# A change to a kernel

A Trainium2 kernel in raw Bass. Each change is traced through the code before it is run; then its result is given, and at the end why.

## The inputs

From the reference program:

~~~python
kernel_name = 'mk_gnn_preln_d4_gnn_r8_f8f24a'
~~~

The reference program's inputs, by name, type and shape:

~~~text
x: float32 [6250, 64]
src: int32 [206250]
dst: int32 [206250]
edge_attr_5: float32 [206250, 5]
edge_attr_64: float32 [206250, 64]
edge_weight: float32 [206250]
L0_gnn_W1: float32 [64, 64]
L0_gnn_b1: float32 [64]
L0_gnn_W2: float32 [64, 64]
L0_gnn_b2: float32 [64]
L0_gnn_W3: float32 [64, 64]
L0_gnn_b3: float32 [64]
L1_gnn_W1: float32 [64, 64]
L1_gnn_b1: float32 [64]
L1_gnn_W2: float32 [64, 64]
L1_gnn_b2: float32 [64]
L2_gnn_Wh: float32 [64, 64]
L2_gnn_bh: float32 [64]
L2_gnn_Wm: float32 [64, 64]
L2_gnn_bm: float32 [64]
L2_gnn_We: float32 [192, 64]
L2_gnn_be: float32 [64]
L2_gnn_Wl: float32 [64, 64]
L2_gnn_r1_W1: float32 [64, 64]
L2_gnn_r1_b1: float32 [64]
L2_gnn_r1_W2: float32 [64, 64]
L2_gnn_r1_b2: float32 [64]
L2_gnn_r2_W1: float32 [64, 64]
L2_gnn_r2_b1: float32 [64]
L2_gnn_r2_W2: float32 [64, 64]
L2_gnn_r2_b2: float32 [64]
L2_gnn_r3_W1: float32 [64, 64]
L2_gnn_r3_b1: float32 [64]
L2_gnn_r3_W2: float32 [64, 64]
L2_gnn_r3_b2: float32 [64]
L3_gnn_W_lin: float32 [64, 128]
L3_gnn_b_lin: float32 [128]
L3_gnn_W_edge: float32 [5, 128]
L3_gnn_b_edge: float32 [128]
L3_gnn_att: float32 [1, 2, 128]
L3_gnn_bias: float32 [64]
~~~

## The kernel

This version passes the check below. Parts that the changes do not touch are left out, as marked.

~~~python
from contextlib import ExitStack
import concourse.bass as bass
from concourse import mybir
F32 = mybir.dt.float32
BF16 = mybir.dt.bfloat16
F16 = mybir.dt.float16
I32 = mybir.dt.int32
ALU = mybir.AluOpType
ACT = mybir.ActivationFunctionType
AX = mybir.AxisListType
P = 128
D = 64
# ... lines 13 to 15 left out
NP = NH * P
# ... lines 17 to 20 left out
CE = NB * BC
# ... lines 22 to 25 left out
TT = -(-TMAX // (4 * U)) * 4 * U
# ... lines 27 to 34 left out
OFF = 4
SPLIT = 8
TA = 4 * P
FA, FB = 8, 12
SLICE = P // SPLIT
PARTS3 = 4
SLICE3 = P // PARTS3
LAG = 8
MASK = -1e25
RD = 2
NB5 = 5
HEADS = 2
LN_EPS = 1e-5
SLOPE = 0.2
BIG = 1e30
# ... lines 50 to 55 stand in the diff
KA = D + 1 + NB5
TQ = TT // 4
PAIRS = U // 2
HI_BITS = 6
assert FA < FB and 4 * U * (FB + 1) <= TA < TT and NG % 4 == 0
assert NG % 8 == 0 and NH <= 1 << HI_BITS and PAIRS * HI_BITS <= 24 and TQ <= 512
PW = HEADS * D + 2 * HEADS
TAIL = HEADS * (NB5 + 1)
MS, ND = 256, 512
NBS, NBD = -(-NP // MS), -(-NP // ND)
SD = NBD
NBLK = NBS * SD + SD + 1
BLK = MS // P * ND
PAD_NODE = 6400
W = 8
TRIO = 3 * W
# ... lines 72 to 74 left out
BITS = 32
# ... lines 76 to 82 left out
assert CE % (4 * TRIO) == 0 and N <= PAD_NODE < 1 << 13 and PAD_NODE // P >= NH and PAD_NODE // MS == NBS
assert PUT_LOOPS == 2 * HALF + 1 and 0 <= H_REST < GROUPS
PART = 5
# ... lines 86 to 88 left out
LASTSUB = (NP - FULL * ND) // P
DUOS = FULL // 2
assert LASTSUB == 1 and NH == 2 * NBS - 1
assert NBS == PART * 5 and FULL % 4 == 0 and PARTS % 4 == 0
# ... lines 93 to 99 left out
assert PARTS % SLOTS16 == 0 and MAIN % 2 == 0 and len(ROUNDS) < PART and NBD == 2 * DUOS + 1 and E // (EXACT + 1) < P
TR_L2, TR_MEAN, TR_BACK, TR_ATT, TR_TAIL = 4, 5, 6, 7, 8
EV_PQ, EV_ATT, EV_TAIL = 5, 7, 8
# ... lines 103 to 109 left out
def build(nc, a, out):
    ctx = ExitStack()
    with ctx:
        def sb(name, shape, dt=F32):
            return ctx.enter_context(nc.sbuf_tensor(name, shape, dt))
# ... lines 115 to 121 left out
        q_table = [nc.dram_tensor(f"q_table{k}", (NP, D), F32).ap() for k in range(2)]
        lo_row = nc.dram_tensor("lo_row", (TT, P), BF16).ap()
        h_table = nc.dram_tensor("h_table", (NP, HW), F32).ap()
# ... lines 125 to 127 left out
        ident = sb("ident", [P, P])
# ... lines 129 to 134 left out
        arena = sb("arena", [P, 12 * CE + TT])
        col = lambda n, dt=F32: arena[:, n * CE:(n + 1) * CE].bitcast(dt)
        hi_f = [col(4), col(2)]
        lo_f = [col(5), col(3)]
        key_i = [col(1, I32), col(0, I32)]
        key_a = col(6, I32)
        tmp_i = col(11, I32)
        bit_i = col(10, I32)
        mask = col(8, I32)
        scan = col(9)
        zeros = col(10)
        pos_f = col(11)
        hi_scratch = arena[0:1, 11 * CE:11 * CE + TT]
        tile_ge = arena[:, 9 * CE:9 * CE + TT]
        full_slot = [arena[:, r * PART * BLK:(r + 1) * PART * BLK] for r in range(SLOTS32)]
        half_slot = [arena[:, r * PART * BLK // 2:(r + 1) * PART * BLK // 2].bitcast(F16) for r in (2, 3, 4, 5, 0, 1, 6, 7)]
# ... lines 151 to 157 stand in the diff
        oht = [edge[:, o4 + n * U * P:o4 + (n + 1) * U * P] for n in range(2)]
        o4 += 2 * U * P
        lo_bc = [edge[:, o4 + n * U * P // 2:o4 + (n + 1) * U * P // 2].bitcast(BF16) for n in range(4)]
        assert o4 + 2 * U * P <= 12 * CE + TT - 2 * NP
        acc_a = arena[:, 0:NH * LA]
        aend = NH * LA
        proj = arena[:, aend:aend + NH * PW].rearrange("p (h w) -> p h w", w=PW)
        gat8 = [arena[:, aend + n * U * HW:aend + (n + 1) * U * HW].rearrange("p (u w) -> p u w", u=U) for n in range(8)]
        aend += 8 * U * HW
        assert NH * PW <= 8 * U * HW
        masked = arena[:, aend:aend + 2 * U * P]
        aend += 2 * U * P
        wrow = [arena[:, aend + n * U * LA:aend + (n + 1) * U * LA].rearrange("p (u h w) -> p u h w", u=U, h=HEADS) for n in range(2)]
        aend += 2 * U * LA
        rec_flat = arena[:, aend:aend + 8 * U * 10].rearrange("p (t r) -> p t r", r=10)
        rec8 = [arena[:, aend + n * U * 10:aend + (n + 1) * U * 10].rearrange("p (u r) -> p u r", u=U) for n in range(8)]
        aend += 8 * U * 10
        ai_tab = arena[:, aend:aend + NH * HEADS]
        aend += NH * HEADS
        assert aend <= 12 * CE + TT
# ... lines 178 to 191 left out
        assert TX * RD <= 2 * CE + CE // 2
# ... lines 193 to 216 left out
        h_wide = sb("h_wide", [D, 2 * CH * P])
# ... lines 218 to 230 left out
        hist16 = arena[:, 8 * CE:8 * CE + 512 + U * P].bitcast(BF16)
# ... lines 232 to 240 left out
        halves = lambda t, n: t[n * D:(n + 1) * D]
# ... lines 242 to 259 left out
        assert 2 * ND + P + OHB * P // 2 <= 2 * U * P
# ... lines 261 to 272 left out
        pen10 = h_flat[:, 0:NG * 10]
        pen_sb = h_flat[0:1, 0:NG * 10].rearrange("o (g h a) -> o g h a", h=HEADS, a=5)
        pen_eq = acc_flat[0:1, 0:NG * PAIRS]
        lo_l3 = [gat_flat[:, n * U * P // 2:(n + 1) * U * P // 2].bitcast(BF16) for n in range(4)]
        oht_l3 = [onehot_t[:], pay[:].rearrange("p q u r -> p (q u r)")[:, 0:U * P]]
        tails = h_flat[:, 0:NH * TAIL].rearrange("p (h w) -> p h w", w=TAIL)
        same = [ctx.enter_context(nc.psum_tensor(f"same{n}", [P, W * P], F32)) for n in range(2)]
        bank = [same[n // 2][:, n % 2 * 512:(n % 2 + 1) * 512] for n in range(4)]
        bank += [ctx.enter_context(nc.psum_tensor(f"bank{n}", [P, 512], F32)) for n in range(4, 8)]
        w_conv = [sb(f"w_conv{k}", [2 * D, D]) for k in range(5)]
        b_conv = [sb(f"b_conv{k}", [2 * D, 1]) for k in range(5)]
        CONVS = ["L0_gnn_W1", "L0_gnn_W2", "L0_gnn_W3", "L1_gnn_W1", "L1_gnn_W2"]
        MLPS = ["h", "r1_1", "r1_2", "m", "r2_1", "r2_2", "r3_1", "r3_2"]
        mlp_name = {"h": ("Wh", "bh"), "m": ("Wm", "bm")}
# ... lines 287 to 295 stand in the diff
        o5, o6 = 2 * HEADS * D, (2 + NB5) * HEADS * D
        att_bc = hs_flat[:, 0:o5].rearrange("p (h t d) -> p h t d", h=HEADS, t=2)
        we5_bc = hs_flat[:, o5:o6].rearrange("p (k h d) -> p k h d", k=NB5, h=HEADS)
        be5_bc = hs_flat[:, o6:o6 + HEADS * D].rearrange("p (h d) -> p h d", h=HEADS)
        w5 = sb("w5", [P, HEADS, NB5])
        c0 = sb("c0", [P, HEADS])
        w_tail = sb("w_tail", [2 * NB5 + 2, D])
        bias_bc = sb("bias_bc", [P, D])
        rden = sb("rden", [P, NH, HEADS])
        s_const = sem("s_const")
        s_key = sem("s_key")
        s_x0 = sem("s_x0")
        s_x = sem("s_x")
        s_w = sem("s_w")
# ... lines 310 to 362 left out
        n_cp = sem("n_cp")
# ... lines 364 to 366 left out
        f_mm = sem("f_mm")
        f_act = sem("f_act")
        f_res = sem("f_res")
# ... lines 370 to 400 left out
        t_b = sem("t_b")
        t_bt = sem("t_bt")
        t_cb = sem("t_cb")
        t_abs = sem("t_abs")
        t_rel = sem("t_rel")
        t_m = sem("t_m")
        t_ai = sem("t_ai")
        t_nt = sem("t_nt")
        t_mm = sem("t_mm")
        t_s = sem("t_s")
        t_ex = sem("t_ex")
        t_w = sem("t_w")
        t_oh = sem("t_oh")
        t_out = sem("t_out")
# ... lines 415 to 421 stand in the diff
            eng.wait_ge(s, value)
            eng.sem_inc(s_passed, 1)
        def live(i, n):
            return not isinstance(i, int) or 0 <= i * 8 + n < NG
        def eights(eng, body):
            for n in range(-8, 8):
                body(0, n)
            with loop(eng, 1, NG // 8 - 1, long=eng.engine == nc.vector.engine) as i:
                for n in range(8):
                    body(i, n)
            for n in range(8):
                body(NG // 8 - 1, n)
        def nth(i, n, lag=LAG):
            return i * 8 + (n + 1 + lag)
# ... lines 436 to 441 left out
        def conv_groups(k, duo, part):
            at = (k * DUOS + duo) * PART + part
# ... lines 444 to 446 left out
            return range(upto(at), upto(at + 1))
# ... lines 448 to 451 left out
        def _(sp):
            for key, name in ((1, "src"), (0, "dst")):
# ... lines 454 to 458 left out
            rows_of = [a[name + "_t"] for name in ("src", "dst")]
            def load_rows(i, j, r):
                for b in range(3):
                    at = bass.ds(i * (2 * TRIO * P) + (j * TRIO + b * W) * P, W * P)
                    for n in range(2):
                        sp.dma_start(rows_i[r][b * BITS + n * 16:b * BITS + n * 16 + 13, :],
                                     rows_of[n][:, at].to_broadcast([13, W * P])).then_inc(s_rows[r], 16)
# ... lines 466 to 552 left out
                sp.dma_start(lo_row[0:TA].rearrange("(b t) e -> t b e", t=P), lo_sb[:, 0:TA // P, :]).then_inc(d_lo, 16)
                sp.wait_ge(d_lo, 16)
            def store_other_digits():
                full = TT // P
                sp.wait_ge(a_lot, 4)
                sp.dma_start(lo_row[TA:full * P].rearrange("(b t) e -> t b e", t=P), lo_sb[:, TA // P:full, :]).then_inc(d_lo, 16)
                sp.dma_start(lo_row[full * P:TT], lo_sb[0:TT - full * P, full, :]).then_inc(d_lo, 16)
                sp.wait_ge(d_lo, 48)
            lo_rows = lo_row.rearrange("(g u) e -> g (u e)", u=U)
            def load_edges(k, i, n):
                for q in range(SPLIT):
                    ps = slice(q * SLICE, (q + 1) * SLICE)
                    sp.dma_start(pay4[n][ps], rec[ps, bass.ds(i * (4 * U) + n * U, U), :]).then_inc(l_pay[n], 16)
                for q in range(SPLIT):
                    ps = slice(q * SLICE, (q + 1) * SLICE)
# ... lines 568 to 574 stand in the diff
                    load_edges(k, 0, n)
                def more(first, end):
                    with loop(sp, first, end) as i:
                        for n in range(4):
                            sp.wait_ge(l_msg, i * 4 + (k * NG + n - 3 + OFF))
                            sp.wait_ge(l_oht, i * 4 + (k * NG + n - 3 + OFF))
                            load_edges(k, i, n)
                if k:
                    more(1, NG // 4)
                else:
                    more(1, FB)
                    store_other_digits()
                    more(FB, NG // 4)
            store_table(EV_PQ, q_table[0], acc[:])
            store_first_digits()
            load_all_edges(0)
            store_table(EV_PQ + 1, q_table[1], acc[:])
# ... lines 592 to 595 left out
            def parts_of(load, landed):
                for q in range(PARTS3):
                    load(slice(q * SLICE3, (q + 1) * SLICE3)).then_inc(landed, 16)
            def scores(i, n):
                if n % 2 == 0 and live(i, n + 6):
                    at = (n + 6) % 8
                    hold(sp, t_w, nth(i, n - 1))
                    parts_of(lambda ps: sp.dma_start(rec_flat[ps, at * U:(at + 2) * U, :],
                                                     rec[ps, bass.ds(i * (8 * U) + (n + 6) * U, 2 * U), 0:10]), t_rec[at // 2])
# ... lines 605 to 622 left out
        def _(pool):
            nc.gpsimd.memset(ident[:], 0.0).then_inc(s_const, 1)
# ... lines 625 to 639 left out
            nc.gpsimd.affine_select(out=ident[:], in_=ident[:], compare_op=ALU.not_equal, fill=1.0,
# ... lines 641 to 701 left out
            def gathers(table, rows, landed, n):
                for u in range(U):
                    nc.gpsimd.indirect_dma_start(
                        rows[n][:, u, :], None, table,
# ... lines 706 to 721 left out
                score_rows(0, n)
            with loop(pool, 1, NG // 8) as i:
                for n in range(8):
                    score_rows(i, n)
        @block.scalar
        def _(act):
            def load(dst, src):
                act.dma_start(dst, src).then_inc(s_w, 16)
                loads[0] += 1
            loads = [0]
            row = lambda v: v.rearrange("(o d) -> o d", o=1)
            for k, name in enumerate(CONVS):
                for n in range(2):
                    load(halves(w_conv[k], n), a[name])
# ... lines 736 to 745 stand in the diff
            load(w_ew[D:D + 1, HEADS:HEADS + D], row(a["L2_gnn_be"]))
            load(w_ha[:, 0:HEADS * D], a["L3_gnn_W_lin"])
            load(b_ha[:, 0:HEADS * D], row(a["L3_gnn_b_lin"]).to_broadcast([P, HEADS * D]))
            load(hs_flat[:, 0:o5],
                 a["L3_gnn_att"].rearrange("o h d -> o (h d)").to_broadcast([P, HEADS * 2 * D]))
            load(hs_flat[:, o5:o6],
                 a["L3_gnn_W_edge"].rearrange("(o k) d -> o (k d)", o=1).to_broadcast([P, NB5 * HEADS * D]))
            load(hs_flat[:, o6:o6 + HEADS * D], row(a["L3_gnn_b_edge"]).to_broadcast([P, HEADS * D]))
            for hd in range(HEADS):
                o = hd * (NB5 + 1)
                load(w_tail[o:o + NB5, :], a["L3_gnn_W_edge"][:, hd * D:(hd + 1) * D])
                load(w_tail[o + NB5:o + NB5 + 1, :], row(a["L3_gnn_b_edge"][hd * D:(hd + 1) * D]))
            load(bias_bc[:], row(a["L3_gnn_bias"]).to_broadcast([P, D]))
            assert loads[0] == W_LOADS, loads[0]
# ... lines 760 to 776 left out
            def fill_record(pair, q, more=True):
                cols = bass.ds(pair * (2 * U) + q * U, U)
                act.copy(ring_i[:, q, :], pos_r[:, cols])
                act.copy(pay[:, q, :, 0], key_f0[:, cols])
                act.copy(pay[:, q, :, 1], lo_r[:, cols])
                act.wait_ge(d_attr[q], pair * 48 + 48)
                act.copy(pay[:, q, :, 2:2 + NB5], a5[:, q])
                for b in range(4):
                    act.wait_ge(p_pre, pair * 8 + (q * 4 + b + 1))
                    last = act.copy(pay[:, q, 2 * b:2 * b + 2, S5:RW],
# ... lines 787 to 795 left out
            def low_digits(key, column, number, q):
                act.wait_ge(p_hist, number + 1)
                for u in range(U):
                    last = act.activation(bh_lo[:, q, u, :], iota_lo[:], ACT.Abs, bias=lo_f[key][:, bass.ds(column + u, 1)], scale=-1.0)
                last.then_inc(a_far, 1)
                act.wait_ge(a_far, number + 1)
                act.activation(bh_lo[:, q], bh_lo[:, q], ACT.Relu, bias=1.0, scale=-1.0).then_inc(a_oh, 1)
# ... lines 803 to 818 left out
            def node_copies(tr, ev, dst, rows):
                for c, (_, n) in enumerate(CHUNKS):
                    act.wait_ge(n_tr, NCH * tr + c + 1)
                    if c >= 2:
                        act.wait_ge(n_mm, NCH * ev + c - 1)
                    act.copy(dst[0:rows, c % 2, 0:n * P], bank[c % 2][0:rows, 0:n * P]).then_inc(n_cp, 1)
# ... lines 825 to 847 left out
            def outputs(k):
                fn = ACT.Identity if k in (2, 4) else ACT.Relu
                for n in range(DUOS):
# ... lines 851 to 854 left out
                    cols = out_t[:, n * ND:(n + 1) * ND]
                    act.activation(cols, cols, fn, bias=b_conv[k][:, 0:1]).then_inc(a_out, 1)
                act.wait_ge(e_scaled, (k + 1) * (DUOS + 1))
                act.activation(out_tail, out_tail, fn, bias=b_conv[k][0:D, 0:1]).then_inc(a_out, 1)
            act.wait_ge(v_put, TRIOS)
            for n in range(DUOS):
                act.wait_ge(p_dinv, n + 1)
                act.copy(dinv_t[n], bank[n % 2][:]).then_inc(a_dinv, 1)
            act.wait_ge(p_dinv, DUOS + 1)
            act.copy(dinv_tail, bank[2][0:D, 0:P]).then_inc(a_dinv, 1)
# ... lines 865 to 869 left out
            outputs(3)
            outputs(4)
            root(3)
            act.wait_ge(s_w, 16 * W_LOADS)
            for q in range(2):
                act.wait_ge(d_scat[q], EI * 16 * U)
            act.wait_ge(d_tab[0], 16)
            act.dma_start(tabs[1][:, TA:TT, :], rec_src.rearrange("(p t) r -> p t r", p=P)[:, TA:TT, 0:RD]).then_inc(d_tab[1], 16)
            def digit_rows(b):
                act.wait_ge(p_lot, b + 1)
                if b < 3:
                    act.copy(lo_sb[:, 4 * b:4 * b + 4, :], bank[b][:].rearrange("p (b e) -> p b e", b=4)).then_inc(a_lot, 1)
                else:
                    act.copy(lo_sb[:, 12, :], bank[b][:, 0:P])
# ... lines 884 to 895 stand in the diff
                    act.wait_ge(l_lo[n], i * (16 * SPLIT) + (k * (NG // 4) + 1) * 16 * SPLIT)
                    act.activation(lo_bc[n], lo_bc[n], ACT.Abs, bias=neg_p[:, 0:1]).then_inc(l_abs, 1)
                def onehot_rows(i, n):
                    act.wait_ge(l_abs, i * 4 + (G + n + 1))
                    act.wait_ge(l_mm, i * 4 + (G + n - 1 + OFF))
                    act.activation(oht[n % 2], lo_bc[n], ACT.Relu, bias=1.0, scale=-1.0).then_inc(l_oht, 1)
                def silu(i, n):
                    act.wait_ge(l_z, i * 4 + (G + n + 1 + OFF))
                    act.wait_ge(l_out, i * 4 + (G + n - 1 + OFF))
                    act.activation(msg[n % 2], gat4[n], ACT.Silu).then_inc(l_fn, 1)
                def group(i, n, left=4):
                    if left > 2:
                        distance(i + (n + 2) // 4, (n + 2) % 4)
                    if left > 1:
# ... lines 910 to 927 left out
            layer_act(0, "h", FT[1])
            digit_rows(0)
            propagate_act(0)
            layer_act(1, "r1_1", FT[2])
            layer_act(2, "r1_2", FT[2])
            layer_act(3, "m", FT[1])
            layer_act(4, "r2_1", FT[2])
            layer_act(5, "r2_2", FT[2])
            layer_act(6, "r3_1", FT[2])
            layer_act(7, "r3_2", FT[2])
# ... lines 938 to 940 left out
            def scores(i, n):
# ... lines 942 to 944 left out
                if live(i, n + 3):
                    act.wait_ge(t_bt, nth(i, n + 3))
                    act.wait_ge(d_bst, nth(i, n + 1) * 16)
                    act.copy(b_sb[(n + 1) % 2], bank[(n + 1) % 2][0:2 * U, 0:P]).then_inc(t_cb, 1)
                if live(i, n + 2):
                    his = buckets(act, 1, i, n + 2, 8)
                    for b in range(PAIRS):
                        last = act.copy(nt[(n + 2) % 4][:, 0:2, b + 1], ai_tab[:, bass.ds(his[b] * HEADS, HEADS)])
# ... lines 953 to 955 left out
                    act.activation(oht_l3[n % 2], lo_l3[(n + 2) % 4], ACT.Relu, bias=1.0, scale=-1.0).then_inc(t_rel, 1)
                if live(i, n + 3):
                    done = i * (32 * PARTS3) + ((n + 3) // 4 + 1) * 16 * PARTS3
                    act.wait_ge(t_lo[(n + 3) % 4], done)
                    act.activation(lo_l3[(n + 3) % 4], lo_l3[(n + 3) % 4], ACT.Abs, bias=neg_p[:, 0:1]).then_inc(t_abs, 1)
# ... lines 961 to 963 left out
        def _(pe):
            mm = nc.tensor.matmul
            pe.wait_ge(s_const, 11)
            for key in (1,):
                pe.wait_ge(v_l[2 * key], NH)
                mm(bank[0][:, 0:NH], tri[:], cnt[:], start=True, stop=True)
                mm(bank[1][:, 0:NH], ones[:], cnt[:], start=True, stop=True).then_inc(p_base, 1)
                pe.wait_ge(v_base, 1)
                for j in range(4):
                    last = mm(bank[2 + j][0:1, 0:TQ], not_first[0:NH, :], tile_ge[0:NH, j * TQ:(j + 1) * TQ],
                              start=True, stop=True)
                last.then_inc(p_hi, 1)
            def edge_terms(pair, q):
                pe.wait_ge(d_attr[q], pair * 48 + 48)
                for b in range(4):
                    pe.wait_ge(a_pre, pair * 8 + (q * 4 + b + 1))
                    for j in range(2):
                        at = attr_in[q][:, (2 * b + j) * P:(2 * b + j + 1) * P]
                        last = mm(bank[4 + b % 2][:, j * (RW - S5):(j + 1) * (RW - S5)], at, w_ew[:], start=True, stop=True)
                    last.then_inc(p_pre, 1)
            def hist_group(number, q):
                pe.wait_ge(v_oh, number + 1)
                pe.wait_ge(a_oh, number + 1)
                for u in range(U):
                    last = mm(bank[6][:, 0:NH], bh_lo[:, q, u, :], bh_hi[:, q, u, :], start=False, stop=False)
                last.then_inc(p_hist, 1)
            def hist_begin(key):
                if key:
                    pe.wait_ge(v_hist, key)
# ... lines 993 to 999 stand in the diff
                        pe.wait_ge(v_h, wait_h)
# ... lines 1001 to 1007 stand in the diff
                if chunk:
                    chunk(0)
                for c, (_, n) in enumerate(CHUNKS):
                    if chunk:
                        if c + 1 < NCH:
                            chunk(c + 1)
                        pe.wait_ge(n_cp, NCH * tr + c + 1)
                    if c >= 2:
                        pe.wait_ge(n_ev, NCH * ev + c - 1)
                    for j in range(n):
                        b, o = bank[2 + c % 2], j * width
                        if o + width > 512:
                            b, o = bank[4 + c % 2], 0
                        last = mm(b[:, o:o + width], lhs(c, j), weights(c) if callable(weights) else weights, start=True, stop=True)
                    last.then_inc(n_mm, 1)
            def spread_dinv():
                for c, (c0_, n) in enumerate(CHUNKS):
# ... lines 1025 to 1028 left out
                    for j in range(n):
                        last = mm(halves(b, half)[:, j * P:(j + 1) * P], dinv[:, c0_ + j:c0_ + j + 1].to_broadcast([P, D]), ident[:],
# ... lines 1031 to 1033 left out
            def rank_heavy():
                pe.wait_ge(v_heavy, 1)
                mm(bank[3][:, 0:NH], tri[:], heavy_at[:], start=True, stop=True)
                mm(bank[3][:, D:D + NH], ones[:], heavy_at[:], start=True, stop=True).then_inc(p_hoh, 1)
            def heavy_round(k, r):
# ... lines 1039 to 1041 left out
                for j in range(n):
                    first, end = b0 + j == 0, b0 + j == NH - 1
                    if k == 0:
                        last = mm(bank[0][:, 0:2], heavy_oh[:, j, :], node_ids[:, b0 + j, :], start=first, stop=end)
                    else:
                        mm(bank[0][:, 0:D], heavy_oh[:, j, :], hs_hi[:, b0 + j, :], start=first, stop=end)
                        last = mm(bank[1][:, 0:2 * D], heavy_oh[:, j, :], hs_low[:, b0 + j].rearrange("p q d -> p (q d)"),
# ... lines 1049 to 1060 left out
            def conv(k):
# ... lines 1062 to 1064 left out
                for duo in range(DUOS):
                    sums = [halves(bank[6 + duo % 2], n) for n in range(2)]
# ... lines 1067 to 1069 left out
                    for part in range(PART):
                        g = duo * 2 * PART + part * 2
                        moving = [cells(landed(k, g + n)) for n in range(2)]
                        for piece in range(pieces):
                            if piece == 1 and duo == 0 and part < 2:
                                pe.wait_ge(v_split, (k - 1) * 3 + part + 1)
                            for cell in range(PART):
                                for half in range(2):
                                    m = (part * PART + cell) * 2 + half
                                    if m < NH:
                                        last = [mm(sums[n], stationary(k, piece, m), moving[n][:, cell, half * ND:(half + 1) * ND],
# ... lines 1081 to 1088 left out
                    if k:
                        pe.wait_ge(v_split, k * 3)
                        pe.wait_ge(v_excess, (k - 1) * DUOS + duo + 2)
                        for n in range(2):
                            last[n] = mm(sums[n], hs_heavy[:], excess_in[:, n * ND:(n + 1) * ND], start=False, stop=False)
                    for j in range(ND // P):
                        for n in range(2):
                            last[n] = mm(sums[n][:, j * P:(j + 1) * P], hs[:, (duo * 2 + n) * (ND // P) + j, :], ident[:],
# ... lines 1097 to 1103 left out
                for n, (half, s0, count) in enumerate(TAILS):
                    moving = tail_cells(landed(k, MAIN + n))
                    for piece in range(pieces):
                        for cell in range(count):
                            last = mm(sums, stationary(k, piece, (s0 + cell) * 2 + half), moving[:, cell, :],
# ... lines 1109 to 1111 left out
                if k:
                    mm(sums, hs_heavy[:], excess_tail[:], start=False, stop=False)
                mm(sums, hs[:, NH - 1, :], ident[:], start=False, stop=True).then_inc(e_part, 1)
            def out_chunk(c, j):
                if c == 2 * DUOS:
                    return out_tail
                return halves(out_t, c % 2)[:, c // 2 * ND + j * P:c // 2 * ND + (j + 1) * P]
            def project_out(k):
                for c, (_, n) in enumerate(CHUNKS):
# ... lines 1121 to 1124 left out
                    for j in range(n):
                        last = mm(bank[2 + c % 2][:, j * D:(j + 1) * D], out_chunk(c, j), halves(w_conv[k], c % 2), start=True, stop=True)
                    last.then_inc(n_mm, 1)
            def back(k, tr):
                for c, (_, n) in enumerate(CHUNKS):
                    if c % 2 == 0:
                        pe.wait_ge(a_out, k * (DUOS + 1) + c // 2 + 1)
                    if c >= 2:
                        pe.wait_ge(n_cp, NCH * tr + c - 1)
                    for j in range(n):
                        o = c % 2 * D
                        last = nc.tensor.transpose(bank[c % 2][:, j * D:(j + 1) * D], out_chunk(c, j), ident[o:o + D, o:o + D])
                    last.then_inc(n_tr, 1)
            def same_edges():
                def tile(i, n):
                    trio, t = n // TRIO, n % W
                    rows = bits[trio % 2][n % TRIO // W * BITS:(n % TRIO // W + 1) * BITS]
# ... lines 1142 to 1144 left out
                    for half in range(2):
                        mm(bank[2 * (n % 2) + half], rows[:, t * P:(t + 1) * P], rows[:, half * 512:(half + 1) * 512],
                           start=True, stop=half != t // 4)
                    mm(same[n % 2][:, t * P:(t + 1) * P], ident16[:], later16[:], start=False, stop=True).then_inc(p_same, 1)
# ... lines 1149 to 1176 left out
            pe.wait_ge(s_w, 16 * W_LOADS)
            for k in range(5):
                if k in (0, 3):
                    tr = 0 if k == 0 else 2
                    project(k, lambda c, j: hT[:, c % 2, j * P:(j + 1) * P], w_conv[k][0:D, :], D,
                            tr=tr, chunk=transposes(tr, 1 if k == 0 else 2))
# ... lines 1183 to 1186 left out
                    with loop(pe, HALF // 2, HALF) as i:
                        two_stretches(i, GROUPS + H_REST - HALF * H_LOOP)
                    hist_end(1)
                    stretch(2 * HALF, None)
                    pe.wait_ge(v_same, CE + 2)
                    rank_heavy()
                    spread_dinv()
                conv(k)
                if k in (2, 4):
                    back(k, 1 if k == 2 else 3)
            def digit_rows(b):
                for j in range(4):
                    m = min(P, TT - (4 * b + j) * P)
                    if m > 0:
# ... lines 1201 to 1216 stand in the diff
                    word = i * 4 + n
                    his = buckets(pe, 1, i, n, 4)
                    pe.wait_ge(l_oht, word + (G + 1 + OFF))
                    pe.wait_ge(l_z, word + (G - 1 + OFF))
                    for u in range(U):
                        last = mm(bank[4 + n % 2][:, u * D:(u + 1) * D], oht[n % 2][:, u * P:(u + 1) * P],
                                  hs_flat[:, bass.ds(his[u // 2] * D, D)], start=True, stop=True)
                    last.then_inc(l_mm, 1)
                def sums(i, n):
                    word = i * 4 + n
                    pe.wait_ge(l_oh, word + (G + 1))
                    pe.wait_ge(l_msg, word + (G + 1 + OFF))
                    pe.wait_ge(l_add, i * (4 * PAIRS) + (n + G - 1 + OFF) * PAIRS)
                    for u in range(U):
                        last = mm(bank[6 + n % 2][:, u // 2 * D:(u // 2 + 1) * D], onehot[:, n % 2, u, :],
# ... lines 1232 to 1235 left out
                    with loop(pe, first, end) as i:
                        for n in range(4):
                            look_up(i + (n + 1) // 4, (n + 1) % 4)
                            sums(i, n)
                if k:
                    groups(0, NG // 4 - 1)
                else:
                    groups(0, FA)
                    pe.wait_ge(d_tab[1], 16)
                    for b in range(1, 4):
                        digit_rows(b)
                    groups(FA, NG // 4 - 1)
                for n in range(4):
                    if n < 3:
# ... lines 1250 to 1280 stand in the diff
            project(EV_ATT, lambda c, j: hT[:, c % 2, j * P:(j + 1) * P], w_ha[:], PW,
                    tr=TR_ATT, chunk=transposes(TR_ATT, 5))
            def scores(i, n):
                if live(i, n + 3):
                    pe.wait_ge(t_b, nth(i, n + 3))
                    pe.wait_ge(t_cb, nth(i, n + 1))
                    nc.tensor.transpose(bank[(n + 1) % 2][0:2 * U, 0:P], b_e[(n + 3) % 4], ident[:]).then_inc(t_bt, 1)
                if live(i, n + 1):
                    pe.wait_ge(t_nt, nth(i, n + 1))
                    pe.wait_ge(t_rel, nth(i, n + 1))
                    pe.wait_ge(t_s, nth(i, n - 1))
                    for u in range(U):
                        last = mm(bank[6 + (n + 1) % 2][:, u * 4:(u + 1) * 4], oht_l3[(n + 1) % 2][:, u * P:(u + 1) * P],
                                  nt[(n + 1) % 4][:, :, u // 2 + 1], start=True, stop=True)
                    last.then_inc(t_mm, 1)
                if live(i, n):
# ... lines 1297 to 1299 left out
                    for u in range(U):
                        o = u // 2 % 2 * LA
                        last = mm(bank[2 + 2 * (n % 2) + u // 4][:, o:o + LA], onehot[:, n % 2, u, :],
# ... lines 1303 to 1305 left out
            project(EV_TAIL, lambda c, j: tail_t[:, c % 2, j * P:(j + 1) * P], w_tail[:], D,
                    tr=TR_TAIL, chunk=transposes(TR_TAIL, 6, src=tails, width=TAIL))
        @block.vector
        def _(dve):
            v = nc.vector
            do = Chain(dve, v_ch)
            def wide(ap, width):
                return ap.unsqueeze(2).to_broadcast([P, ap.shape[1], width])
# ... lines 1314 to 1328 left out
            do(v.tensor_tensor(not_first[:], ones[:, 0:1], ident[:, 0:1], ALU.subtract))
            do(v.tensor_copy(ident16[:], ident[:]))
# ... lines 1331 to 1348 left out
            src, dst = key_i[1], key_i[0]
            do(v.tensor_scalar(key_a, src, 8, None, ALU.logical_shift_right))
            do(v.tensor_scalar(bit_i, dst, 9, None, ALU.logical_shift_right))
            do(v.scalar_tensor_tensor(key_a, key_a, float(SD), bit_i, ALU.mult, ALU.add))
            do(v.tensor_scalar(key_a, key_a, 17, None, ALU.logical_shift_left))
            for part, keep_bits, shift in ((src, P - 1, 10), (src, P, 2), (dst, ND - 1, 0)):
                do(v.tensor_scalar(bit_i, part, keep_bits, shift, ALU.bitwise_and, ALU.logical_shift_left))
                do(v.tensor_tensor(key_a, key_a, bit_i, ALU.bitwise_or))
            def rank(key):
# ... lines 1358 to 1373 left out
                do(v.tensor_tensor(diag[0:NH, :], first_tile[0:NH, :], ident[0:NH, 0:NH], ALU.mult))
# ... lines 1375 to 1410 left out
            def hist_group(key, column, number, q):
                dve.wait_ge(p_hist, number + 1)
                cols = bass.ds(column, U)
                v.tensor_tensor(bh_hi[:, q], iota_hi[:].unsqueeze(1).to_broadcast([P, U, NH]),
                                wide(hi_f[key][:, cols], NH), ALU.is_equal).then_inc(v_oh, 1)
# ... lines 1416 to 1486 left out
            dve.wait_ge(s_w, 16 * W_LOADS)
            for part in range(2):
                o = HEADS * D + (1 - part) * HEADS
                for rows, tile in ((D, w_ha), (P, b_ha)):
                    both = acc_flat[0:rows, 0:HEADS * D].rearrange("p (h d) -> p h d", h=HEADS)
                    do(v.tensor_tensor(both, tile[:, 0:HEADS * D].rearrange("p (h d) -> p h d", h=HEADS),
                                       att_bc[0:rows, :, part, :], ALU.mult))
# ... lines 1494 to 1574 left out
            for k in range(5):
                for c, (c0_, n) in enumerate(CHUNKS):
                    dve.wait_ge(n_mm, NCH * k + c + 1)
                    v.tensor_tensor(hs[:, c0_:c0_ + n, :],
                                    bank[2 + c % 2][:, 0:n * D].rearrange("p (h d) -> p h d", d=D),
                                    wide(dinv[:, c0_:c0_ + n], D), ALU.mult).then_inc(n_ev, 1)
# ... lines 1581 to 1612 left out
                if k in (2, 4):
                    for c, (c0_, n) in enumerate(CHUNKS):
                        dve.wait_ge(n_tr, NCH * (1 if k == 2 else 3) + c + 1)
                        xs = x[:, c0_:c0_ + n, :]
                        v.tensor_tensor(xs, xs, bank[c % 2][:, 0:n * D].rearrange("p (h d) -> p h d", d=D), ALU.add)\
                            .then_inc(n_cp, 1)
                    dve.wait_ge(n_cp, NCH * (2 if k == 2 else 4))
# ... lines 1620 to 1624 left out
            def propagate(k):
                if k:
                    dve.wait_ge(d_table, 16)
                for c, (c0_, n) in enumerate(CHUNKS):
                    dve.wait_ge(n_mm, NCH * (EV_PQ + k) + c + 1)
                    pq = bank[2 + c % 2][:, 0:n * 2 * D].rearrange("p (h d) -> p h d", d=2 * D)
                    do(v.tensor_copy(hs[:, c0_:c0_ + n, :], pq[:, :, 0:D]))
                    v.tensor_copy(acc[:, c0_:c0_ + n, :], pq[:, :, D:2 * D]).then_inc(n_ev, 1)
                if k == 1:
                    for c, (c0_, n) in enumerate(CHUNKS):
                        dve.wait_ge(n_tr, NCH * TR_BACK + c + 1)
                        xs = x[:, c0_:c0_ + n, :]
                        v.tensor_tensor(xs, xs, bank[c % 2][:, 0:n * D].rearrange("p (h d) -> p h d", d=D), ALU.add)\
                            .then_inc(n_cp, 1)
# ... lines 1639 to 1684 left out
                edge_part(0, 0)
                for n in range(4):
                    group(0, n, first=n == 0)
                def groups(first, end):
                    with loop(dve, first, end) as i:
                        for n in range(4):
                            group(i, n)
                if k:
                    groups(1, NG // 4 - 1)
                else:
                    groups(1, FB)
                    dve.wait_ge(d_tab[1], 16)
                    groups(FB, NG // 4 - 1)
                for n in range(4):
# ... lines 1699 to 1714 stand in the diff
            residual(7, 3, FT[2])
            propagate(1)
            do(v.tensor_tensor(acc[:], acc[:], wide(mean_w[:], D), ALU.mult))
            dve.wait_ge(n_cp, NCH * (TR_BACK + 1))
            do(v.tensor_tensor(x[:], x[:], acc[:], ALU.add))
            norm_relu(3)
            for c, (c0_, n) in enumerate(CHUNKS):
                dve.wait_ge(n_mm, NCH * EV_ATT + c + 1)
                m = min(n, 3)
                last = v.tensor_tensor(proj[:, c0_:c0_ + m, :],
                                       bank[2 + c % 2][:, 0:m * PW].rearrange("p (h d) -> p h d", d=PW),
                                       b_ha[:].unsqueeze(1).to_broadcast([P, m, PW]), ALU.add)
                if n > 3:
                    do(last)
                    last = v.tensor_tensor(proj[:, c0_ + 3, :], bank[4 + c % 2][:, 0:PW], b_ha[:], ALU.add)
# ... lines 1730 to 1760 left out
            def mask_scores(i, n):
                dve.wait_ge(t_bb[n % 2], i * (64 * PARTS3) + (n // 2 + 1) * 16 * PARTS3)
                dve.wait_ge(t_abs, nth(i, n))
                for b in range(PAIRS):
                    e = slice(b * 2 * P, (b + 1) * 2 * P)
# ... lines 1766 to 1792 left out
            def weighted(i, n):
# ... lines 1794 to 1796 left out
                for u0 in (0, U // 2):
                    us = slice(u0, u0 + U // 2)
# ... lines 1799 to 1894 left out
            for c, (c0_, n) in enumerate(CHUNKS):
                dve.wait_ge(n_mm, NCH * EV_TAIL + c + 1)
                xs = x[:, c0_:c0_ + n, :]
# ... lines 1898 to 1901 left out
def kernel(**inputs):
# ... lines 1903 to 1907 left out
    for name, value in inputs.items():
        v = np.ascontiguousarray(value)
        if name == "edge_weight":
            continue
        if name in ("src", "dst"):
# ... lines 1913 to 1915 left out
            aps[name + "_t"] = nc.dram_tensor("in_" + name + "_t", t.shape, mybir.dt.from_np(t.dtype), kind="ExternalInput").ap()
        elif name in ("edge_attr_5", "edge_attr_64"):
            v = np.concatenate([v, np.zeros((EP - E, v.shape[1]), v.dtype)])
            if name == "edge_attr_5":
                t = np.ascontiguousarray(v.reshape(P, CE, NB5).transpose(2, 1, 0)).reshape(NB5, CE * P)
                arrays["in_edge_attr_5t"] = t
                aps["edge_attr_5t"] = nc.dram_tensor("in_edge_attr_5t", t.shape, mybir.dt.from_np(t.dtype), kind="ExternalInput").ap()
# ... lines 1923 to 1925 left out
        aps[name] = nc.dram_tensor("in_" + name, v.shape, mybir.dt.from_np(v.dtype), kind="ExternalInput").ap()
# ... lines 1927 to 1929 left out
~~~

## The check

Each version is built for the chip and then run in the instruction-level simulator with its race detector on. The run must end, and the outputs must be finite and agree with the reference within bounds. A version can fail by a data race, a semaphore race, a deadlock, NaN or inf, wrong values, a read of memory that it has not written, or a refusal by the build. The simulator fills memory that was never written with NaN and refuses most reads of bytes that still belong to an earlier tile.

## Change 1, to the kernel above

~~~diff
--- before.py
+++ after.py
@@ -50,6 +50,7 @@
 CH = 4
 CHUNKS = [(c, min(CH, NH - c)) for c in range(0, NH, CH)]
 NCH = len(CHUNKS)
+UNITS = -(-NCH // 2)
 LH = D + NB5 + 1
 LA = HEADS * LH
 HW = HEADS * D + HEADS
@@ -151,7 +152,8 @@
         staged = half_slot[6:8]
         cells = lambda slot: slot.rearrange("p (c x) -> p c x", c=PART)
         tail_cells = lambda slot: slot[:, 0:13 * P].rearrange("p (c x) -> p c x", c=13)
-        FT = [arena[0:D, n * NP:(n + 1) * NP] for n in range(3)]
+        FT = [arena[:, n * UNITS * CH * P:(n + 1) * UNITS * CH * P] for n in range(3)]
+        assert 3 * UNITS * CH * P <= 2 * NP
         edge = arena[:, 2 * NP:12 * CE + TT]
         pay4 = [edge[:, n * U * RW:(n + 1) * U * RW].rearrange("p (u r) -> p u r", u=U) for n in range(4)]
         o4 = 4 * U * RW
@@ -287,9 +289,19 @@
         for r in "123":
             for s in "12":
                 mlp_name[f"r{r}_{s}"] = (f"r{r}_W{s}", f"r{r}_b{s}")
-        w_mlp = {m: sb(f"w_{m}", [D, D]) for m in MLPS}
-        b_mlp = {m: sb(f"b_{m}", [D, 1]) for m in MLPS}
-        w_pq = sb("w_pq", [D, 2 * D])
+        w_mlp = {m: sb(f"w_{m}", [2 * D, D]) for m in MLPS}
+        b_mlp = {m: sb(f"b_{m}", [2 * D, 1]) for m in MLPS}
+        w_pq = sb("w_pq", [2 * D, 2 * D])
+        def unit(t, u):
+            if u < UNITS - 1:
+                return t[:, u * CH * P:(u + 1) * CH * P]
+            return t[0:D, u * CH * P:u * CH * P + CHUNKS[-1][1] * P]
+        def of_chunk(t, c, at=0):
+            return halves(t, c % 2)[:, at:at + CHUNKS[c][1] * P]
+        def feat(t, c):
+            return of_chunk(t, c, c // 2 * CH * P)
+        def chunks_upto(u):
+            return min(2 * u + 2, NCH)
         w_ew = sb("w_ew", [KA, HEADS + 2 * D])
         w_ha = sb("w_ha", [D, PW])
         b_ha = sb("b_ha", [P, PW])
@@ -415,7 +427,7 @@
         t_add = sem("t_add")
         t_step = sem("t_step")
         d_out = sem("d_out")
-        W_LOADS = 4 * len(CONVS) + 2 * len(MLPS) + 15
+        W_LOADS = 4 * len(CONVS) + 4 * len(MLPS) + 17
         def loop(eng, first, end, long=False):
             return nc.Fori(first, end, engines=[eng.engine], hint_back_edge=long, head_slot={eng.engine: 0})
         def hold(eng, s, value):
@@ -568,7 +580,6 @@
                     sp.dma_start(lo_bc[n][ps], lo_rows[bass.ds(i * 4 + n, 1), :].to_broadcast([SLICE, U * P])).then_inc(l_lo[n], 16)
             def load_all_edges(k):
                 if k:
-                    sp.wait_ge(f_res, NCH * 4)
                     sp.wait_ge(l_msg, NG + OFF)
                     sp.wait_ge(l_oht, NG + OFF)
                 for n in range(4):
@@ -736,10 +747,12 @@
                     load(halves(b_conv[k], n), a[name.replace("W", "b")].rearrange("(d o) -> d o", o=1))
             for m in MLPS:
                 wn, bn = mlp_name[m]
-                load(w_mlp[m][:], a["L2_gnn_" + wn])
-                load(b_mlp[m][:], a["L2_gnn_" + bn].rearrange("(d o) -> d o", o=1))
-            load(w_pq[:, 0:D], a["L2_gnn_We"][0:D, :])
-            load(w_pq[:, D:2 * D], a["L2_gnn_We"][D:2 * D, :])
+                for n in range(2):
+                    load(halves(w_mlp[m], n), a["L2_gnn_" + wn])
+                    load(halves(b_mlp[m], n), a["L2_gnn_" + bn].rearrange("(d o) -> d o", o=1))
+            for n in range(2):
+                load(halves(w_pq, n)[:, 0:D], a["L2_gnn_We"][0:D, :])
+                load(halves(w_pq, n)[:, D:2 * D], a["L2_gnn_We"][D:2 * D, :])
             act.wait_ge(v_wz, 1)
             load(w_ew[0:D, HEADS:HEADS + D], a["L2_gnn_We"][2 * D:3 * D, :])
             load(w_ew[0:D, HEADS + D:HEADS + 2 * D], a["L2_gnn_Wl"])
@@ -884,12 +897,13 @@
                     act.copy(lo_sb[0:TT % P, 13, :], bank[b][0:TT % P, P:2 * P]).then_inc(a_lot, 1)
             for c, (c0_, n) in enumerate(CHUNKS):
                 act.wait_ge(n_tr, NCH * TR_L2 + c + 1)
-                act.copy(FT[0][:, c0_ * P:(c0_ + n) * P], bank[c % 2][0:D, 0:n * P]).then_inc(n_cp, 1)
+                act.copy(feat(FT[0], c), of_chunk(bank[c % 2], c)).then_inc(n_cp, 1)
             def layer_act(j, m, dst):
-                for c, (c0_, n) in enumerate(CHUNKS):
-                    act.wait_ge(f_mm, NCH * j + c + 1)
-                    act.activation(dst[:, c0_ * P:(c0_ + n) * P], bank[2 + c % 2][0:D, 0:n * P], ACT.Silu,
-                                   bias=b_mlp[m][:, 0:1]).then_inc(f_act, 1)
+                for u in range(UNITS):
+                    rows = slice(0, 2 * D if u < UNITS - 1 else D)
+                    act.wait_ge(f_mm, UNITS * j + u + 1)
+                    act.activation(unit(dst, u), bank[2 + (UNITS * j + u) % 2][rows, 0:unit(dst, u).shape[1]], ACT.Silu,
+                                   bias=b_mlp[m][rows, 0:1]).then_inc(f_act, 1)
             def propagate_act(k):
                 G = k * NG
                 def distance(i, n):
@@ -993,7 +1007,7 @@
                 mm(bank[6][:, 0:NH], zero_bf[:, 0:P], zero_bf[:, 0:NH], start=True, stop=False)
             def hist_end(key):
                 mm(bank[6][:, 0:NH], zero_bf[:, 0:P], zero_bf[:, 0:NH], start=False, stop=True).then_inc(p_hist_end, 1)
-            def transposes(tr, wait_h, src=h, width=D):
+            def transposes(tr, wait_h, src=h, width=D, spread=False):
                 def chunk(c):
                     c0_, n = CHUNKS[c]
                     if c == 0:
@@ -1001,7 +1015,10 @@
                     if c >= 2:
                         pe.wait_ge(n_cp, NCH * tr + c - 1)
                     for j in range(n):
-                        last = nc.tensor.transpose(bank[c % 2][0:width, j * P:(j + 1) * P], src[:, c0_ + j, :], ident[:])
+                        if spread:
+                            last = mm(halves(bank[c % 2], c % 2)[:, j * P:(j + 1) * P], src[:, c0_ + j, :], ident[:], start=True, stop=True)
+                        else:
+                            last = nc.tensor.transpose(bank[c % 2][0:width, j * P:(j + 1) * P], src[:, c0_ + j, :], ident[:])
                     last.then_inc(n_tr, 1)
                 return chunk
             def project(ev, lhs, weights, width, tr=None, chunk=None):
@@ -1201,16 +1218,17 @@
                         last = nc.tensor.transpose(bank[b][0:m, j * P:(j + 1) * P],
                                                    tabs[1][:, (4 * b + j) * P:(4 * b + j) * P + m, 1], ident[:])
                 last.then_inc(p_lot, 1)
-            chunk = transposes(TR_L2, 3)
+            chunk = transposes(TR_L2, 3, spread=True)
             for c in range(NCH):
                 chunk(c)
             def layer_pe(j, m, src, ready, value):
-                pe.wait_ge(ready, value)
-                for c, (c0_, n) in enumerate(CHUNKS):
-                    if c >= 2:
-                        pe.wait_ge(f_act, NCH * j + c - 1)
-                    mm(bank[2 + c % 2][0:D, 0:n * P], w_mlp[m][:], src[:, c0_ * P:(c0_ + n) * P],
-                       start=True, stop=True).then_inc(f_mm, 1)
+                for u in range(UNITS):
+                    pe.wait_ge(ready, value(u))
+                    if UNITS * j + u >= 2:
+                        pe.wait_ge(f_act, UNITS * j + u - 1)
+                    for c in range(2 * u, chunks_upto(u)):
+                        last = mm(of_chunk(bank[2 + (UNITS * j + u) % 2], c), halves(w_mlp[m], c % 2), feat(src, c), start=True, stop=True)
+                    last.then_inc(f_mm, 1)
             def propagate(k):
                 G = k * NG
                 def look_up(i, n):
@@ -1250,31 +1268,35 @@
                         look_up(NG // 4 - 1, n + 1)
                     sums(NG // 4 - 1, n)
             def ft(c, j):
-                return FT[1][:, (c * CH + j) * P:(c * CH + j + 1) * P]
-            layer_pe(0, "h", FT[0], n_cp, NCH * (TR_L2 + 1))
-            pe.wait_ge(f_act, NCH)
-            project(EV_PQ, ft, w_pq[:], 2 * D)
+                return feat(FT[1], c)[:, j * P:(j + 1) * P]
+            copied = lambda tr: lambda u: NCH * tr + chunks_upto(u)
+            units = lambda j: lambda u: UNITS * j + u + 1
+            pq = lambda c: halves(w_pq, c % 2)
+            layer_pe(0, "h", FT[0], n_cp, copied(TR_L2))
+            pe.wait_ge(f_act, UNITS)
+            project(EV_PQ, ft, pq, 2 * D)
             pe.wait_ge(n_ev, NCH * (EV_PQ + 1))
             pe.wait_ge(d_tab[0], 16)
             digit_rows(0)
             propagate(0)
-            chunk = transposes(TR_MEAN, 4)
+            chunk = transposes(TR_MEAN, 4, spread=True)
             for c in range(NCH):
                 chunk(c)
-            layer_pe(1, "r1_1", FT[1], n_cp, NCH * (TR_MEAN + 1))
-            layer_pe(2, "r1_2", FT[2], f_act, NCH * 2)
-            layer_pe(3, "m", FT[1], f_res, NCH)
-            layer_pe(4, "r2_1", FT[1], f_res, NCH * 2)
-            layer_pe(5, "r2_2", FT[2], f_act, NCH * 5)
-            layer_pe(6, "r3_1", FT[1], f_res, NCH * 3)
-            layer_pe(7, "r3_2", FT[2], f_act, NCH * 7)
-            pe.wait_ge(f_res, NCH * 4)
-            project(EV_PQ + 1, ft, w_pq[:], 2 * D)
+            layer_pe(1, "r1_1", FT[1], n_cp, copied(TR_MEAN))
+            layer_pe(2, "r1_2", FT[2], f_act, units(1))
+            layer_pe(3, "m", FT[1], f_res, units(0))
+            layer_pe(4, "r2_1", FT[1], f_res, units(1))
+            layer_pe(5, "r2_2", FT[2], f_act, units(4))
+            layer_pe(6, "r3_1", FT[1], f_res, units(2))
+            layer_pe(7, "r3_2", FT[2], f_act, units(6))
+            pe.wait_ge(f_res, UNITS * 4)
+            project(EV_PQ + 1, ft, pq, 2 * D)
             for c, (c0_, n) in enumerate(CHUNKS):
                 if c >= 2:
                     pe.wait_ge(n_cp, NCH * TR_BACK + c - 1)
                 for j in range(n):
-                    last = nc.tensor.transpose(bank[c % 2][:, j * D:(j + 1) * D], ft(c, j), ident[0:D, 0:D])
+                    o = c % 2 * D
+                    last = nc.tensor.transpose(bank[c % 2][:, j * D:(j + 1) * D], ft(c, j), ident[o:o + D, o:o + D])
                 last.then_inc(n_tr, 1)
             pe.wait_ge(n_cp, NCH * (TR_BACK + 1))
             propagate(1)
@@ -1699,16 +1721,14 @@
                     group(NG // 4 - 1, n, more=False, last=n == 3)
                 gather_sums(NG // 4 - 1, 3)
             def residual(j, n, other):
-                for c, (c0_, m) in enumerate(CHUNKS):
-                    dve.wait_ge(f_act, NCH * j + c + 1)
-                    cols = slice(c0_ * P, (c0_ + m) * P)
-                    v.tensor_tensor(FT[1][:, cols], FT[1][:, cols], other[:, cols], ALU.add).then_inc(f_res, 1)
+                for u in range(UNITS):
+                    dve.wait_ge(f_act, UNITS * j + u + 1)
+                    v.tensor_tensor(unit(FT[1], u), unit(FT[1], u), unit(other, u), ALU.add).then_inc(f_res, 1)
             propagate(0)
             v.tensor_tensor(h[:], acc[:], wide(mean_w[:], D), ALU.mult).then_inc(v_h, 1)
             for c, (c0_, n) in enumerate(CHUNKS):
                 dve.wait_ge(n_tr, NCH * TR_MEAN + c + 1)
-                cols = slice(c0_ * P, (c0_ + n) * P)
-                v.tensor_tensor(FT[1][:, cols], FT[1][:, cols], bank[c % 2][0:D, 0:n * P], ALU.add).then_inc(n_cp, 1)
+                v.tensor_tensor(feat(FT[1], c), feat(FT[1], c), of_chunk(bank[c % 2], c), ALU.add).then_inc(n_cp, 1)
             residual(2, 0, FT[2])
             residual(3, 1, FT[0])
             residual(5, 2, FT[2])
~~~

### Trace

1. The hunks, in order.
- `UNITS = -(-NCH // 2)`: a new constant.
- `FT`: three arena views, now 128 rows by `UNITS*CH*P` columns, were 64 rows by `NP`. An assert is added.
- `w_mlp`, `b_mlp`, `w_pq`: doubled rows. New helpers `unit`, `of_chunk`, `feat`, `chunks_upto`.
- `W_LOADS`: new count for `s_w`.
- `load_all_edges`: the `f_res` wait is removed on the SP queue.
- Scalar loads: each MLP weight is loaded to both halves.
- Scalar copies and `layer_act`: banks 0 to 3, `n_cp`, `f_mm`, `f_act`.
- `transposes`: `spread` option, banks 0 and 1.
- `layer_pe`: banks 2 and 3, units instead of chunks.
- Tensor sequence: new ready values, `pq`, `ft`, the TR_BACK transpose.
- `residual` and the mean add on the vector engine: `f_res`, `n_cp`.

2. Sizes. `NBS == PART * 5` gives 25, and `NH == 2 * NBS - 1` gives 49, so NP = 6272. `NBD = -(-NP // ND)` is 13. CHUNKS has 13 entries, the last being (48, 1), so NCH = 13 and UNITS = 7. Each FT is 7*4*128 = 3584 columns. Three take 10752, against 2*NP = 12544, so the assert holds. FT[0] is columns 0 to 3584, FT[1] to 7168, FT[2] to 10752. Chunk c sits in half c%2 at column (c//2)*512. Chunk 12 is in the lower half at 3072, 128 wide. `unit(t, 6)` is `t[0:D, 3072:3200]`, exactly chunk 12. Units 0 to 5 are 128 rows by 512 columns, chunks 2u and 2u+1, all four tiles wide. No unwritten byte is covered.

3. Do the upper 64 rows hit another tenant? The old FT[0] and FT[1] covered columns 0 to 12544 of rows 0 to 63, and the new range lies inside those columns. The printed arena tenants used here span 128 partitions (`full_slot`, `half_slot`, `acc_a`, `proj`), so they already had to be dead or unborn for the lower rows. `tabs` and others are defined in lines left out. `tabs[1]` is read as `tabs[1][:, ..., 1]` over all partitions during propagate(0), while FT[1] was already live. Nothing printed lives only in rows 64 to 127 there. As for `proj` and the layer 3 writers, `proj` is written after `norm_relu(3)`, which follows the wait `n_cp, NCH * (TR_BACK + 1)`, and so follows the last FT[1] reads.

4. Weight loads. CONVS give 4*5 = 20. MLPS give 8*2*2 = 32. `w_pq` goes from 2 loads to 4, so the remainder goes from 15 to 17. The sum is 69 = `4*5 + 4*8 + 17`, and `assert loads[0] == W_LOADS` agrees. Both halves of weights and biases are written before the waits `s_w, 16 * W_LOADS` on scalar, tensor and vector. Space: a tile of 64 rows already reserved its bytes on all 128 partitions, so there is no growth.

5. The removed wait. Old FT[2] was columns 12544 to 18816, over `edge`, hence `sp.wait_ge(f_res, NCH * 4)`. New FT ends at 10752, below `edge` at 12544. Are `pay4` and `lo_bc` still protected from readers in propagate(0)? The waits `l_msg, NG + OFF` and `l_oht, NG + OFF` stay. Inside `more`, the slot reuse condition for group g is `g - 3 + OFF`, meaning group g-4 is done. NG + OFF is the same condition for the last group. Left in place, the old value 52 would never have been met, since `f_res` now ends at 28; no such wait remains in the printed lines.

6. `spread=True`. For c even, `mm(halves(bank[0], 0)[:, j*P:...], h tile [128, 64], ident)` yields h^T, 64 by 128, in partitions 0 to 63. For c odd, it lands in bank 1, partitions 64 to 127. `act.copy(feat(FT[0], c), of_chunk(bank[c % 2], c))` reads the same rows and n*P columns. The four `start=True` writes clear bits, not data, and each overwrites its own columns, so earlier columns survive, as the Trainium skill's PSUM page states. Reuse: `n_cp >= NCH*tr + c - 1` frees the bank for c-2.

7. `layer_pe` banks. With g = 7j+u, the bank is 2 + g%2, and the wait is `f_act >= g-1`, i.e. unit g-2 evacuated. g=0 and 1: no wait; previous users are the conv(4) project evictions, whose results PE has already consumed. g=7: bank 3, wait 6. g=14: bank 2, wait 13. g=55: bank 3, wait 54. Does g=7 meet digit row copies from bank 3? Those scalar copies precede later `l_oht` increments that PE waits for in groups FA onward, and the scalar queue is FIFO. Project EV_PQ starts after `f_act >= 7`, and EV_PQ+1 after `f_res >= 28`, which implies `f_act` 56. Banks 2 and 3 are free in both.

8. Two matmuls per unit share a bank: chunk 2u reads rows 0 to 63 and writes partitions 0 to 63, chunk 2u+1 reads rows 64 to 127 and writes 64 to 127. Is this the row-tile collision? The PSUM page quotes AWS that different row tiles may not access one bank at the same time, but it records the measured error for one bank × quadrant, with different quadrants of a bank independent. Here quadrants {0,1} and {2,3} are disjoint. Any residual risk is in how strictly the simulator treats row tiles. The first `start=True` group's bits are not touched by the second. Only the last carries `f_mm`; matmuls complete in program order per the TensorE page. N = 512 fp32 fills one bank, which is legal.

9. Ready values. `copied(TR_L2)(u)` = 52 + min(2u+2, 13): 54 at u=0, 60 at u=3, 65 at u=6. `copied(TR_MEAN)` runs 67 to 78. `units(1)(u)` = 8+u for layer 2, produced by layer 1. `units(4)` = 29+u is layer 4's output for layer 5; `units(6)` = 43+u for layer 7. `f_res` order is residual n giving 7n+u+1: layer 3 takes units(0), layer 4 units(1), layer 6 units(2). Each semaphore in these stretches is raised by one engine in order, so no other increment satisfies a wait. No cycle: each PE wait on `f_act` or `f_res` names an item with smaller g, and the scalar and vector waits name the matmul and the activation of the same g.

10. In-place and reuse hazards at unit grain. Layer 2 writes FT[2] unit u after `f_mm` 15+u, so PE has read it. Layer 3 writes FT[1] unit u after PE waited `f_res` u+1. Layer 4 writes FT[2] unit u: residual 0's read of it ended before `f_res` u+1, which layer 3's unit u waited for, ahead of layer 4 on PE. Layer 6 writes FT[2] unit u: residual 2's read is covered by `f_res` 15+u. Residual(5,2) reads FT[1] unit u, written by residual(3,1): PE waited for `f_res` 8+u at layer 4, then layer 5 raised `f_act`, which the vector engine waits for. Residual(7,3) closes the same way through layer 6. Residual(2,0) reads the mean add of chunks 2u and 2u+1, covered by `copied(TR_MEAN)(u)`.

11. Is `project` with halves consistent? `lhs(c, j)` is `feat(FT[1], c)[:, j*P:(j+1)*P]` and weights are `halves(w_pq, c % 2)` through the existing `callable` test, so both start at 64 for odd c. Output is 128 partitions by 128 columns, with four tiles filling 512. Row tiles 0 and 64 go to banks 2 and 3 respectively. TR_BACK uses `ident[o:o + D, o:o + D]` with o = 64 for odd c, a true identity block, and `in_` starts at 64 too. The vector evacuation still expects [128, D] tiles.

12. Operand starts: activation input, output and bias all start at 0 for units, and `feat` copies and adds start at 0 or 64 on both operands. The vector mean add has one PSUM input. These are legal.

13. Weighing. The counts, halves, bank reuse and transitive orders close. The riskiest new access is the upper half of FT over arena columns 0 to 10752. It is closed by `assert 3 * UNITS * CH * P <= 2 * NP` together with 128-partition neighbours. The next is two row tiles in one bank, closed by disjoint quadrants. A pass is forecast; what remains uncertain is hidden arena tenants.

Verdict before the run: it passes the check (chance of passing: 87 in 100).

### Result

The version passed the check. It also gave the right result on a Trainium2 chip.

## Why change 1 passed

A near version failed with a data race:

~~~text
PsumBankConflict: PSUM bank conflict (core 0): PE WRITE(same1) and the earlier Activation READ(same1) both use PSUM bank 2, partitions 0-31, and nothing orders them: the earlier instruction is Activation instruction #6765 and engine PE is only synchronized with Activation instructions through #6764.
Prior Instruction I-19053 : ACT Activation wait:S[f_mm]>=14 out=[dt.float32@arena_set+10240:[[21312, 64], [1, 128]]] in=[dt.float32@same1_set:[[1024, 64], [1, 128]], dt.float32@b_r1_1_set:[[1, 64], [1, 1]], 1, 0] func=ActivationFunctionType.Silu  update:S[f_act]++1
[cut]
~~~

From that version to this one:

~~~diff
--- before.py
+++ after.py
@@ -903,5 +903,5 @@
                     rows = slice(0, 2 * D if u < UNITS - 1 else D)
                     act.wait_ge(f_mm, UNITS * j + u + 1)
-                    act.activation(unit(dst, u), bank[2 + u % 2][rows, 0:unit(dst, u).shape[1]], ACT.Silu,
+                    act.activation(unit(dst, u), bank[2 + (UNITS * j + u) % 2][rows, 0:unit(dst, u).shape[1]], ACT.Silu,
                                    bias=b_mlp[m][rows, 0:1]).then_inc(f_act, 1)
             def propagate_act(k):
@@ -1228,5 +1228,5 @@
                         pe.wait_ge(f_act, UNITS * j + u - 1)
                     for c in range(2 * u, chunks_upto(u)):
-                        last = mm(of_chunk(bank[2 + u % 2], c), halves(w_mlp[m], c % 2), feat(src, c), start=True, stop=True)
+                        last = mm(of_chunk(bank[2 + (UNITS * j + u) % 2], c), halves(w_mlp[m], c % 2), feat(src, c), start=True, stop=True)
                     last.then_inc(f_mm, 1)
             def propagate(k):
~~~

The easiest place to break is the step from one layer to the next. `UNITS` is 7, which is odd. `layer_pe` waits only for `f_act` at `UNITS * j + u - 1`, so the unit two before the current one has left PSUM, while the one just before may not have. That is enough only if neighbouring units alternate banks across the whole run of layers, and `bank[2 + (UNITS * j + u) % 2]` on both engines ensures this.

With `bank[2 + u % 2]` in the near version, unit 6 of a layer and unit 0 of the next both take bank 2. The message's Activation waits `S[f_mm]>=14` and reads 64 rows of 128 columns with `b_r1_1`: layer 1, unit 6, number 13, whose completion makes `f_act` 14. The conflicting PE write is likely layer 2, unit 0, which waits for `f_act` 13 and, through `units(1)`, 8. The message agrees: PE is synchronized only through the instruction before. In the passing version unit 14 takes bank 2 and unit 13 takes bank 3.

Before the change, `pe.wait_ge(ready, value)` stood once per layer with full-layer values such as `NCH * 2`, so every earlier bank read was finished. The rule that `f_act` must cover the last reader of the bank comes from code and message. The PSUM skill page also requires ordering by bank and quadrant.

The trace in hindsight. The forecast was right. Step 7 decided it: it numbered the units across layers and tested 7, 14 and 55, where a layer boundary or the end could break the alternation. Step 13 ranked the arena overlap and the row tiles first, although the near version broke at the bank parity of step 7.

Step 3 rests partly on left-out lines, such as the definition of `tabs`. Step 7 rests on the unprinted place of the later scalar `digit_rows` calls and on unprinted eviction waits of the conv stage. The simulator and chip results support both. The doubt in step 8 about two row tiles in one bank is settled for this arrangement: the two outputs lie in different quadrants, the simulator accepts them, and the chip gave the right result.

To carry over. When a whole-layer wait is replaced by per-unit waits over two alternating PSUM banks, check the last unit of one layer against the first of the next. With an odd unit count and no whole-layer wait between one layer and the next, the bank index must follow the same running count as the semaphore wait.
